# A change to a kernel

A Trainium2 kernel in raw Bass. Each change is traced through the code before it is run; then its result is given, and at the end why.

## The inputs

From the reference program:

~~~python
kernel_name = 'mk_adj_resnorm_d2_adj_r2_0dbd99'
~~~

The reference program's inputs, by name, type and shape:

~~~text
x: float32 [128, 128, 128]
adj: float32 [128, 128]
L0_gnn_Wg0: float32 [128, 128]
L0_gnn_bg0: float32 [128]
L0_gnn_Wg1: float32 [128, 128]
L0_gnn_bg1: float32 [128]
L0_gnn_Wih: float32 [4, 512, 128]
L0_gnn_Whh: float32 [4, 512, 128]
L0_gnn_bih: float32 [4, 512]
L0_gnn_bhh: float32 [4, 512]
L1_gnn_Wq: float32 [128, 128]
L1_gnn_bq: float32 [128]
L1_gnn_Wk: float32 [128, 128]
L1_gnn_bk: float32 [128]
L1_gnn_Wv: float32 [128, 128]
L1_gnn_bv: float32 [128]
L1_gnn_Wo: float32 [128, 128]
L1_gnn_bo: float32 [128]
L1_gnn_alpha: float32 []
L1_gnn_gamma: float32 []
~~~

## The kernel

This version passes the check below. Parts that the changes do not touch are left out, as marked.

~~~python
from contextlib import ExitStack
import concourse.bass as bass
from concourse import mybir
F32 = mybir.dt.float32
F32R = mybir.dt.float32r
ALU = mybir.AluOpType
ACT = mybir.ActivationFunctionType
AX = mybir.AxisListType
NB, T, D = 128, 128, 128
GB, QB = 16, 4
NG, NQ = NB // GB, GB // QB
QW = QB * T
GW = GB * T
MAX_SKIP = 4
EPS = 1e-5
MASKED = -1e30
SCALE = float(D) ** -0.5
GI, GF, GG, GO = range(4)
STEPS = ([(1, 0, 0), (4, 0, 0), (1, 1, 0), (4, 0, 1), (1, 2, 0), (4, 0, 2), (1, 3, 0), (4, 0, 3)]
         + [(2, c, s) for s in range(2) for c in range(2)]
         + [(3, c, s) for s in range(3) for c in range(2)])
NCHUNK = {1: 4, 2: 2, 3: 2, 4: 1}
NSTEP = len(STEPS)
FILL = [
# ... lines 25 to 43 left out
START = [
# ... lines 45 to 52 left out
DRAIN = [
# ... lines 54 to 72 left out
END = [
# ... lines 74 to 79 left out
    [],
    [("OUT", 3, 2)],
    [], [], [], [], [], [], [], [], [], [],
]
LOOP_FIRST, LOOP_ROUNDS = 3, 2
def fill(it):
    return {-1: START, NG: DRAIN, NG + 1: END}.get(it, FILL)
def order(it):
    return [job for slot in fill(it) for job in slot]
EARLY, LATE = range(2)
ACT_PARTS = {"AGG1": [("hi", 0, LATE)], "PROJ1": [("hi", 1, EARLY)], "AGG2": [("hi", 0, LATE)],
             "PROJ2": [("hi", 1, EARLY)], "LN1": [("norm", 1, LATE)], "OUT": [("norm", 1, LATE)],
             "XT": [("hi", 0, LATE)], "KQ": [("hi", 0, LATE), ("shift", 2, EARLY)],
             "VAL": [("hi", 0, LATE)], "SCORE": [("exp", 1, EARLY)], "PT": [("hi", 0, LATE)],
             "PV": [("hi", 1, EARLY)]}
DVE_PARTS = {"AGG1": [("lo", 0, LATE)], "PROJ1": [("sum", 0, LATE), ("lo", 1, EARLY)],
# ... lines 96 to 99 left out
POOL_PARTS = {"AGG1": [("split", -3, LATE)], "LN1": [("norm", 0, LATE)], "KQ": [("prepare", 0, LATE)],
              "SCORE": [("norm", 1, LATE)], "OUT": [("norm", 0, LATE)]}
SP_PARTS = {"AGG1": [("load", -4, LATE)], "OUT": [("load", 1, LATE), ("store", 2, LATE)]}
def due(parts, it, k, when=LATE):
    found = []
    for later in range(3, -5, -1):
        step, wrap = (k - later) % NSTEP, -((k - later) // NSTEP)
        slots = fill(it - wrap if isinstance(it, int) else None)
        first = sum(len(slot) for slot in slots[:step])
        for n, (stage, _, _) in enumerate(slots[step]):
            found += [(first + n, wrap, part) for part, steps, at in parts.get(stage, [])
                      if steps == later and at == when]
    return found
def graph_resnorm_kernel(nc, x, adj, Wg0, bg0, Wg1, bg1, Wih, Whh, bih, bhh,
                         Wq, bq, Wk, bk, Wv, bv, Wo, bo, alpha, gamma, out):
    with ExitStack() as ctx:
        def sb(name, cols, dt=F32, rows=128):
            return ctx.enter_context(nc.sbuf_tensor(name, [rows, cols], dt))
        def sem(name):
            return ctx.enter_context(nc.semaphore(name))
        def quad(ap):
            return ap.rearrange("p (b t) -> p b t", b=QB)
        def spread(ap):
            return ap.unsqueeze(1).to_broadcast([128, QB, 128])
        gate_bank = [ctx.enter_context(nc.psum_tensor(f"gate_bank{i}", [128, 512], F32)) for i in range(4)]
        side_bank = [ctx.enter_context(nc.psum_tensor(f"side_bank{i}", [128, 512], F32)) for i in range(4)]
        ident = sb("ident", 128)
# ... lines 127 to 141 left out
        minus_half = sb("minus_half", 8)
# ... lines 143 to 145 left out
        neg_half = sb("neg_half", 4)
# ... lines 147 to 155 left out
        final = [sb(f"final{n}", GW) for n in range(2)]
# ... lines 157 to 160 left out
        x1 = sb("x1", GW)
        stats1 = sb("stats1", NQ * QB * 6)
        stats2 = sb("stats2", NQ * QB * 6)
        moments = sb("moments", 8 * 4)
        factors1 = sb("factors1", NQ * 2 * QB)
        factors2 = sb("factors2", NQ * 2 * QB)
# ... lines 167 to 178 left out
        refined = sb("refined", QW)
        refined_parts = [sb(f"refined_{h}", QW, F32R) for h in ("hi", "lo")]
        y2 = [sb(f"y2_{n}", QW) for n in range(NQ)]
        const_loaded = sem("const_loaded")
        lstm_loaded = sem("lstm_loaded")
        setup_pe = sem("setup_pe")
        weights_transposed = sem("weights_transposed")
        weights_hi = sem("weights_hi")
        weights_lo = sem("weights_lo")
        setup_dve = sem("setup_dve")
        setup_pool = sem("setup_pool")
        xg_loaded = [sem(f"xg_loaded{q}") for q in range(NQ)]
        x1_loaded = [sem(f"x1_loaded{q}") for q in range(NQ)]
        y2_stored = [sem(f"y2_stored{q}") for q in range(NQ)]
        gate_ready = [sem(f"gate_ready{i}") for i in range(4)]
# ... lines 194 to 210 left out
        y1_factors = sem("y1_factors")
        y2_factors = sem("y2_factors")
        x1_ready = sem("x1_ready")
# ... lines 214 to 222 left out
        y2_ready = sem("y2_ready")
        def f32(ap):
            return ap.bitcast(F32)
        def wait(eng, s, value):
            if not isinstance(value, int) or value > 0:
                eng.wait_ge(s, value)
        def nth(group, q):
            return group * NQ + (q + 1)
        def counted(it, f):
            if isinstance(it, int):
                return f(it)
            first = f(LOOP_FIRST)
            rate = f(LOOP_FIRST + 1) - first
            assert all(f(LOOP_FIRST + n) == first + n * rate for n in range(2 * LOOP_ROUNDS))
            return it * rate + (first - LOOP_FIRST * rate)
        def quad_stats(stats, q, b):
            at = (q * QB + b) * 6
            return stats[:, at:at + 6]
        def bat(ap, b):
            return ap[:, b * 128:(b + 1) * 128]
        def entry(job):
            it, _, place, wrap = job
            return order(it - wrap if isinstance(it, int) else None)[place]
        def group_of(job):
            it, _, _, wrap = job
            return it - (wrap + entry(job)[2])
        def parity_of(job):
            _, parity, _, wrap = job
            return (parity - wrap - entry(job)[2]) % 2
        def in_range(group):
            return not isinstance(group, int) or 0 <= group < NG
        def present(job):
            return in_range(group_of(job))
        def find(job, stage, q, groups_back=0):
            it, parity, _, wrap = job
            behind = wrap + entry(job)[2] + groups_back
            for w in range(-1, 4):
                jobs = order(it - w if isinstance(it, int) else None)
                if (stage, q, behind - w) in jobs:
                    return it, parity, jobs.index((stage, q, behind - w)), w
            return None
        def jobs_before(it, place):
            return sum(1 for t in range(-1, it + 1) for n, (_, _, lag) in enumerate(order(t))
                       if 0 <= t - lag < NG and (t < it or n < place))
        def turn(job):
            it, _, place, wrap = job
            bank = jobs_before((it if isinstance(it, int) else LOOP_FIRST) - wrap, place) % 4
            return bank, counted(it, lambda t: jobs_before(t - wrap, place) // 4)
        def products_done(eng, job):
            bank, before = turn(job)
            wait(eng, side_ready[bank], before + 1)
        def bank_read(eng, job):
            bank, before = turn(job)
            wait(eng, side_read[bank], before + 1)
        def step_group(it, k):
            return it - (STEPS[k][0] == 4)
        def has_step(it, k):
            return in_range(step_group(it, k))
        def steps_before(it, k, kind=lambda step: True):
            return counted(it, lambda t: sum(
                1 for u in range(0, t + 1) for n, step in enumerate(STEPS)
                if kind(step) and has_step(u, n) and (u < t or n < k)))
        def is_split(step):
            return step != (4, 0, 3)
        def splits_before(it, k):
            return steps_before(it, k, is_split)
        def gate_uses(it, gate, k):
            return steps_before(it, k, lambda step: gate != GF or step[2] > 0)
        def lane(p, chunk):
            return {1: 0, 4: 1}.get(p, chunk)
        def cell_of(p, chunk):
            return packed(cell[:, lane(p, chunk) * 512:(lane(p, chunk) + 1) * 512], p)
        def window(tile, p, chunk, s):
            nb = GB // NCHUNK[p]
            nw = T // p
            return tile[:, chunk * nb * T:(chunk + 1) * nb * T].rearrange(
                "h (b t) -> h b t", b=nb)[:, :, s:s + p * (nw - 1) + 1:p]
        def packed(tile, p):
            nb = GB // NCHUNK[p]
            nw = T // p
            return tile[:, 0:nb * nw].rearrange("h (b w) -> h b w", b=nb)
        def gate_tile(it, k, gate):
            turn_of = steps_before(it if isinstance(it, int) else LOOP_FIRST, k) % 2
            at = (turn_of * 4 + gate) * 512
            return gates[:, at:at + 512]
        def w_index(p, gate):
            return (p - 1) * 4 + gate
        raw_ih, raw_hh = final[1], x1
        raw = gates
        raw_at = {n: raw[:, i * 128:(i + 1) * 128] for i, n in enumerate(
            ("adj", "Wq", "Wk", "Wv", "Wo", "Wg0", "Wg1", "bg0", "bg1", "bo"))}
        transposed = raw[:, 1280:1792]
        adjT_f, wqT, wkT, wvT = (transposed[:, i * 128:(i + 1) * 128] for i in range(4))
        bq_wide = raw[:, 1792:1920]
# ... lines 317 to 324 left out
        row_sum, parent, keep, row_const = (columns[:, i:i + 1] for i in range(5, 9))
        bih_rows = raw[0:16, 2816:2944]
        bhh_rows = raw[0:16, 2944:3072]
        N_CONST = 15
        (PE_TRANSPOSED, PE_FOLDED, PE_SHIFTS, PE_MIXT, PE_OUTBIAS) = range(1, 6)
        PE_BIAS = 6
        LSTM_JOBS = [("ih", 1), ("ih", 2), ("hh", 2), ("ih", 3), ("hh", 3), ("ih", 4), ("hh", 4)]
        GATE_PARTS = [(0, 2, 0.5), (2, 3, 1.0), (3, 4, 0.5)]
        DVE_TRANSPOSED, DVE_WIDE = 1, 4
        def lstm_scale(kind, p, s):
            return s if kind == "ih" and p == 1 else 0.5 * s
        def lstm_dst(kind, p, half_index):
            w, base = (wih, (p - 1) * 4) if kind == "ih" else (whh, (p - 2) * 4)
            return w[half_index][:, base * 128:(base + 4) * 128]
        DVE_AP = 9
        DVE_MIXT = 10
        DVE_SHIFT_ROWS = 11
        DVE_BIAS_ROWS = 12
        SETUP_DVE = 35
        def weights_due(it, k):
            if isinstance(it, int) and (it, k) == (-1, 4):
                return [0]
            return [k] if isinstance(it, int) and it == 0 and 1 <= k < len(LSTM_JOBS) else []
        block = ctx.enter_context(nc.Block())
        def iterations(eng, body):
            for it in range(-1, LOOP_FIRST):
                body(it, it % 2)
            with eng.Fori(0, LOOP_ROUNDS) as pair:
                body(pair * 2 + LOOP_FIRST, LOOP_FIRST % 2)
                body(pair * 2 + (LOOP_FIRST + 1), (LOOP_FIRST + 1) % 2)
            for it in range(LOOP_FIRST + 2 * LOOP_ROUNDS, NG + 2 + 1):
                body(it, it % 2)
        x_quads = x.rearrange("(n b) t d -> n t b d", b=QB)
        out_quads = out.rearrange("(n b) t d -> n t b d", b=QB)
        @block.sync
        def _(sp):
            def load_const(dst, src):
                sp.dma_start(dst, src).then_inc(const_loaded, 16)
            with nc.allow_non_contiguous_dma(reason="bias columns, 4 bytes each"):
                load_const(raw_at["adj"], adj)
                for name, w in (("Wq", Wq), ("Wk", Wk), ("Wv", Wv), ("Wo", Wo), ("Wg0", Wg0), ("Wg1", Wg1)):
                    load_const(raw_at[name], w)
                for name, b in (("bg0", bg0), ("bg1", bg1), ("bo", bo)):
                    load_const(raw_at[name], b.rearrange("(a d) -> a d", a=1).to_broadcast([128, 128]))
                for col, b in ((bq_col, bq), (bk_col, bk), (bv_col, bv)):
                    load_const(col, b.rearrange("(d a) -> d a", a=1))
                for col, b in ((alpha_col, alpha), (gamma_col, gamma)):
                    load_const(col, b.rearrange("(a d) -> a d", a=1).to_broadcast([128, 1]))
                for q in range(NQ):
                    sp.dma_start(quad(xg[:, q * QW:(q + 1) * QW]), x_quads[q]).then_inc(xg_loaded[q], 16)
                sp.dma_start(raw_ih[:].rearrange("r (g h) -> r g h", g=16),
                             Wih.rearrange("p (g r) h -> r (p g) h", g=4)).then_inc(lstm_loaded, 16)
                sp.dma_start(raw_hh[:].rearrange("r (g h) -> r g h", g=16),
                             Whh.rearrange("p (g r) h -> r (p g) h", g=4)).then_inc(lstm_loaded, 16)
                sp.dma_start(bih_rows, bih.rearrange("p (g h) -> (p g) h", g=4)).then_inc(lstm_loaded, 16)
                sp.dma_start(bhh_rows, bhh.rearrange("p (g h) -> (p g) h", g=4)).then_inc(lstm_loaded, 16)
            def body(it, parity):
                for k in range(NSTEP):
                    if isinstance(it, int) and (it, k) == (0, 12):
                        sp.wait_ge(weights_lo, 3 * len(LSTM_JOBS))
                        for q in range(NQ):
                            sp.dma_start(quad(x1[:, q * QW:(q + 1) * QW]), x_quads[q]).then_inc(x1_loaded[q], 16)
                    for place, wrap, part in due(SP_PARTS, it, k):
                        job = (it, parity, place, wrap)
                        stage, q, _ = entry(job)
                        g = group_of(job)
                        cols = slice(q * QW, (q + 1) * QW)
                        if not present(job):
                            continue
                        if stage == "AGG1":
                            if isinstance(g, int) and g == 0:
                                continue
                            wait(sp, x_split, nth(g - 1, q))
                            sp.dma_start(quad(xg[:, cols]), x_quads[g * NQ + q]).then_inc(xg_loaded[q], 16)
                        elif part == "load":
                            if not in_range(g + 1):
                                continue
                            bank_read(sp, job)
                            sp.dma_start(quad(x1[:, cols]), x_quads[(g + 1) * NQ + q]).then_inc(x1_loaded[q], 16)
                        else:
                            wait(sp, y2_ready, nth(g, q))
                            sp.dma_start(out_quads[g * NQ + q], quad(y2[q][:])).then_inc(y2_stored[q], 16)
            iterations(sp, body)
            for q in range(NQ):
                sp.wait_ge(y2_stored[q], 16 * NG)
        @block.gpsimd
        def _(pool):
            pool.memset(minus_half[:], -0.5).then_inc(setup_pool, 1)
            pool.memset(one[:], 1.0).then_inc(setup_pool, 1)
            pool.memset(inv_d[:], 1.0 / D).then_inc(setup_pool, 1)
            pool.memset(eps[:], EPS).then_inc(setup_pool, 1)
            pool.memset(neg_half[:], -0.5).then_inc(setup_pool, 1)
            pool.memset(ident[:], 0.0).then_inc(setup_pool, 1)
            pool.wait_ge(setup_pool, 6)
            pool.affine_select(out=ident[:], in_=ident[:], compare_op=ALU.not_equal, fill=1.0,
                               base=0, pattern=[[-1, 128]], channel_multiplier=1).then_inc(setup_pool, 1)
            chain_length = 5
            norms = [0]
            def body(it, parity):
                if isinstance(it, int) and it == LOOP_FIRST + 2 * LOOP_ROUNDS:
                    norms[0] += (LOOP_ROUNDS - 1) * 2 * 2 * NQ
                def step(ins, n):
                    ins.then_inc(pool_step, 1)
                    done = norms[0] * chain_length + n
                    if not isinstance(it, int):
                        done = it * (2 * NQ * chain_length) + (done - (LOOP_FIRST + (parity != LOOP_FIRST % 2)) * 2 * NQ * chain_length)
                    pool.wait_ge(pool_step, done)
                def norm_factors(stats, q, factors, ready):
                    st = stats[:, q * QB * 6:(q + 1) * QB * 6].rearrange("p (b s) -> p b s", s=6)
                    m = moments[:].rearrange("p (k b) -> p k b", b=QB)
                    pair = moments[:, 0:8].rearrange("p (k b) -> p b k", b=QB)
                    tt = pool.tensor_tensor
                    tt(m[:, 4], st[:, :, 2], st[:, :, 5], ALU.add)
                    step(tt(pair, st[:, :, 1:5:3], minus_half[:].rearrange("p (b k) -> p b k", b=QB), ALU.mult), 1)
                    tt(m[:, 5], m[:, 4], inv_d[:], ALU.mult)
                    tt(m[:, 2], m[:, 0], m[:, 1], ALU.add)
                    step(tt(m[:, 3], m[:, 0], m[:, 1], ALU.subtract), 2)
                    tt(m[:, 4], m[:, 5], eps[:], ALU.add)
                    step(tt(m[:, 6], m[:, 3], m[:, 3], ALU.mult), 3)
                    step(tt(m[:, 7], m[:, 4], m[:, 6], ALU.add), 4)
                    step(tt(factors[:, q * 8:q * 8 + 4], m[:, 7], neg_half[:], ALU.pow), 5)
                    tt(factors[:, q * 8 + 4:q * 8 + 8], m[:, 2], factors[:, q * 8:q * 8 + 4],
                       ALU.mult).then_inc(ready, 1)
                    norms[0] += 1
                def split_x(job, q):
                    g = group_of(job)
                    n = q % 2
                    src = xg[:, q * QW:(q + 1) * QW]
                    wait(pool, xg_loaded[q], 16 * (g + 1))
                    before = find(job, "AGG1", (q - 2) % NQ, int(q < 2))
                    if before and present(before):
                        bank_read(pool, before)
                    pool.tensor_tensor(xs[n][0][:], src, one[:].to_broadcast([128, QW]), ALU.mult).then_inc(x_hi, 1)
                    wait(pool, x_hi, nth(g, q))
                    pool.tensor_tensor(xs[n][1][:], src, f32(xs[n][0][:]), ALU.subtract).then_inc(x_split, 1)
                for k in range(NSTEP):
                    for place, wrap, part in due(POOL_PARTS, it, k):
# ... lines 462 to 464 left out
                        if not present(job):
                            continue
                        if stage == "AGG1":
                            split_x(job, q)
                        elif stage == "LN1":
                            wait(pool, y1_stats, nth(g, q))
                            norm_factors(stats1, q, factors1, y1_factors)
                        elif stage == "KQ":
                            src = x1[:, q * QW:(q + 1) * QW]
                            wait(pool, x1_ready, nth(g, q))
                            wait(pool, row_ready, nth(g, q) - 1)
                            pool.tensor_tensor(quad(row_product[:]), quad(src), spread(query_row[:]),
                                               ALU.mult).then_inc(row_product_ready, 1)
                            wait(pool, y2_stored[q], 16 * g)
                            pool.tensor_tensor(quad(y2[q][:]), quad(src), spread(out_bias[:]),
                                               ALU.add).then_inc(y2_base, 1)
                        elif stage == "SCORE":
                            wait(pool, exp_inverse, nth(g, q))
                            pool.tensor_tensor(quad(prob[:]), quad(expo[:]),
                                               exp_inv[:].unsqueeze(2).to_broadcast([128, QB, 128]),
                                               ALU.mult).then_inc(prob_ready, 1)
                        else:
                            wait(pool, y2_stats, nth(g, q))
                            norm_factors(stats2, q, factors2, y2_factors)
            iterations(pool, body)
        @block.scalar
        def _(act):
            def copy(dst, src, **kw):
                return act.activation(dst, src, ACT.Copy, **kw)
            def split_weights(j):
                kind, p = LSTM_JOBS[j]
                act.wait_ge(weights_transposed, j + 1)
                for a, b, s in GATE_PARTS:
                    copy(lstm_dst(kind, p, 0)[:, a * 128:b * 128], gate_bank[GF][:, a * 128:b * 128],
                         scale=lstm_scale(kind, p, s)).then_inc(weights_hi, 1)
            def side_part(job, part):
                stage, q, _ = entry(job)
                bank = side_bank[turn(job)[0]][:]
                g = group_of(job)
                h2 = [tile[:, q * QW:(q + 1) * QW] for tile in state[parity_of(job)]]
                done = act_hi.get(stage)
                if stage in ("AGG1", "AGG2", "XT", "VAL", "PT"):
                    dst = {"AGG1": agg1, "AGG2": agg2, "XT": x1T[q % 2], "VAL": value[q % 2], "PT": probT}[stage]
                    products_done(act, job)
                    copy(dst[0][:], bank).then_inc(done, 1)
                elif stage in ("LN1", "OUT"):
                    tile, factors, known, ready = (
                        (x1[:, q * QW:(q + 1) * QW], factors1, y1_factors, x1_ready) if stage == "LN1"
                        else (y2[q], factors2, y2_factors, y2_ready))
                    wait(act, known, nth(g, q))
                    for b in range(QB):
                        at = q * 8 + b
                        ins = act.activation(bat(tile, b), bat(tile, b), ACT.Identity,
                                             scale=factors[:, at:at + 1], bias=factors[:, at + 4:at + 5])
                    ins.then_inc(ready, 1)
                elif stage == "KQ" and part == "shift":
                    wait(act, row_product_ready, nth(g, q))
                    for b in range(QB):
                        ins = copy(bat(row_product, b), bat(row_product, b),
                                   accum_out=row_shift[:, q * QB + b:q * QB + b + 1])
                    ins.then_inc(row_ready, 1)
                elif stage == "KQ":
                    products_done(act, job)
                    act.activation(query[0][:], bank, ACT.Identity, bias=key_bias[:, 0:1]).then_inc(done, 1)
                elif stage in ("PROJ1", "PROJ2"):
                    bank_read(act, job)
                    src, dst = (sum1[:], h1[0][:]) if stage == "PROJ1" else (sum2[:], h2[0])
                    act.activation(dst, src, ACT.Relu).then_inc(done, 1)
                elif part == "exp":
                    wait(act, score_max, nth(g, q))
                    for b in range(QB):
                        ins = act.activation(bat(expo, b), bat(score, b), ACT.Exp, bias=neg_max[:, b:b + 1],
                                             accum_out=exp_sum[:, b:b + 1])
                    ins.then_inc(exp_ready, 1)
                else:
                    bank_read(act, job)
                    copy(refined_parts[0][:], refined[:]).then_inc(done, 1)
            def side_parts(it, parity, k, when):
                for place, wrap, part in due(ACT_PARTS, it, k, when):
                    if present((it, parity, place, wrap)):
                        side_part((it, parity, place, wrap), part)
            def body(it, parity):
                for k, (p, c, s) in enumerate(STEPS):
                    if has_step(it, k):
                        for gate in (GI, GG, GF, GO):
                            if gate == GF and s == 0:
                                continue
                            wait(act, gate_ready[gate], gate_uses(it, gate, k) + 1)
                            act.activation(packed(gate_tile(it, k, gate), p), packed(gate_bank[gate], p), ACT.Tanh,
                                           bias=gate_bias[:, w_index(p, gate):w_index(p, gate) + 1]
                                           ).then_inc(gate_read[gate], 1)
                    side_parts(it, parity, k, EARLY)
                    if has_step(it, k):
                        wait(act, cell_ready, steps_before(it, k) + 1)
                        act.activation(packed(cell_tanh, p), cell_of(p, c), ACT.Tanh, scale=0.5
                                       ).then_inc(cell_tanh_ready, 1)
                    side_parts(it, parity, k, LATE)
                    for j in weights_due(it, k):
                        split_weights(j)
            iterations(act, body)
        @block.vector
        def _(dve):
            count = [0]
            def done(ins):
                count[0] += 1
                ins.then_inc(setup_dve, 1)
            def own():
                dve.wait_ge(setup_dve, count[0])
            ts, tt, stt, cp = dve.tensor_scalar, dve.tensor_tensor, dve.scalar_tensor_tensor, dve.tensor_copy
            dve.wait_ge(const_loaded, 16 * N_CONST)
            dve.wait_ge(setup_pe, PE_TRANSPOSED)
            done(cp(transposed, side_bank[0][:]))
            done(cp(bq_wide, bq_col.to_broadcast([128, 128])))
# ... lines 578 to 625 left out
            done(ts(mask_bias[:], mask_bias[:], row_const, None, ALU.add))
            dve.wait_ge(setup_pe, PE_OUTBIAS)
            done(cp(out_bias[:], gate_bank[0][:, 0:128]))
            dve.wait_ge(setup_pe, PE_BIAS)
            done(ts(gate_bias[:], gate_bank[1][:, 0:16], 0.5, None, ALU.mult))
            own()
            done(cp(gate_bias[:, 2:16:4], gate_bank[1][:, 2:16:4]))
            assert count[0] == SETUP_DVE, count[0]
            def split_weights(j):
                kind, p = LSTM_JOBS[j]
                dve.wait_ge(weights_hi, 3 * (j + 1))
                for a, b, s in GATE_PARTS:
                    cols = slice(a * 128, b * 128)
                    stt(out=lstm_dst(kind, p, 1)[:, cols], in0=gate_bank[GF][:, cols],
                        scalar=lstm_scale(kind, p, s), in1=f32(lstm_dst(kind, p, 0)[:, cols]),
                        op0=ALU.mult, op1=ALU.subtract).then_inc(weights_lo, 1)
            def side_part(job, part):
                stage, q, _ = entry(job)
                number, _ = turn(job)
                bank = side_bank[number][:]
                read = side_read[number]
                g = group_of(job)
                h2 = [tile[:, q * QW:(q + 1) * QW] for tile in state[parity_of(job)]]
                if stage in ("AGG1", "AGG2", "XT", "VAL", "PT"):
                    dst = {"AGG1": agg1, "AGG2": agg2, "XT": x1T[q % 2], "VAL": value[q % 2], "PT": probT}[stage]
                    wait(dve, act_hi[stage], nth(g, q))
                    tt(dst[1][:], bank, f32(dst[0][:]), ALU.subtract).then_inc(read, 1)
                elif stage == "KQ":
                    wait(dve, act_hi[stage], nth(g, q))
                    stt(out=query[1][:], in0=bank, scalar=key_bias[:, 0:1], in1=f32(query[0][:]),
                        op0=ALU.add, op1=ALU.subtract).then_inc(read, 1)
                elif stage in ("PROJ1", "PROJ2"):
                    total, const = (sum1, bias1) if stage == "PROJ1" else (sum2, bias2)
# ... lines 659 to 720 left out
            def new_hidden(it, k, parity):
                p, c, s = STEPS[k]
                to = packed(gate_tile(it, k, GO), p)
                parity = (parity - (p == 4)) % 2
                kept = s == p - 1
                full = window(final[parity], p, c, s) if kept else packed(fresh, p)
                count = steps_before(it, k) + 1
                wait(dve, gate_read[GO], gate_uses(it, GO, k) + 1)
                wait(dve, cell_tanh_ready, count)
                stt(out=full, in0=to, scalar=1.0, in1=packed(cell_tanh, p), op0=ALU.add, op1=ALU.mult
                    ).then_inc(h_full, 1)
                if not is_split((p, c, s)):
                    return
                hi, lo = ((window(t, p, c, s) for t in state[parity]) if kept
                          else (packed(t, p) for t in hidden[lane(p, c)]))
                wait(dve, h_full, count)
                cp(hi, full).then_inc(h_hi, 1)
                wait(dve, h_hi, splits_before(it, k) + 1)
                tt(lo, full, f32(hi), ALU.subtract).then_inc(h_split, 1)
            def side_parts(it, parity, k, when):
                for place, wrap, part in due(DVE_PARTS, it, k, when):
                    if present((it, parity, place, wrap)):
                        side_part((it, parity, place, wrap), part)
            def body(it, parity):
                for k in range(NSTEP):
                    if has_step(it, k):
                        new_cell(it, k)
                    side_parts(it, parity, k, EARLY)
                    if has_step(it, k):
                        new_hidden(it, k, parity)
                    side_parts(it, parity, k, LATE)
                    for j in weights_due(it, k):
                        split_weights(j)
            iterations(dve, body)
        @block.tensor
        def _(pe):
            def mm(dst, lhsT, rhs, start, stop):
                return nc.tensor.matmul(dst, lhsT, rhs, start=start, stop=stop)
            pe.wait_ge(const_loaded, 16 * N_CONST)
            pe.wait_ge(setup_pool, 7)
            for i, name in enumerate(("adj", "Wq", "Wk", "Wv")):
                ins = nc.tensor.transpose(bat(side_bank[0], i), raw_at[name], ident[:])
            ins.then_inc(setup_pe, 1)
            pe.wait_ge(setup_dve, DVE_WIDE)
            mm(side_bank[3][:, 128:256], bk_wide, wqT, True, True)
            mm(side_bank[1][:, 0:128], adjT_f, raw_at["bg0"], True, True)
            mm(side_bank[1][:, 128:256], raw_at["bg1"], adjT_f, True, True)
            mm(side_bank[1][:, 256:384], wqT, wkT, True, True)
            mm(side_bank[1][:, 384:512], wvT, raw_at["Wo"], True, True).then_inc(setup_pe, 1)
            mm(side_bank[2][:, 0:128], bv_wide, raw_at["Wo"], True, True)
            mm(side_bank[2][:, 128:129], wkT, bq_col, True, True)
            mm(side_bank[2][:, 130:131], bq_wide, bk_col, True, True).then_inc(setup_pe, 1)
            pe.wait_ge(setup_dve, DVE_AP)
            nc.tensor.transpose(side_bank[3][:, 0:128], mixing, ident[:]).then_inc(setup_pe, 1)
            pe.wait_ge(setup_dve, DVE_SHIFT_ROWS)
            mm(gate_bank[0][:, 0:128], mixT_f, shift_rows, True, True).then_inc(setup_pe, 1)
            pe.wait_ge(setup_dve, DVE_BIAS_ROWS)
            nc.tensor.transpose(gate_bank[1][:, 0:16], bih_rows, ident[0:16, 0:16]).then_inc(setup_pe, 1)
            pe.wait_ge(setup_dve, SETUP_DVE)
            def transpose_weights(j):
                kind, p = LSTM_JOBS[j]
                if j > 0:
                    pe.wait_ge(weights_lo, 3 * j)
                src = raw_ih if kind == "ih" else raw_hh
                for gate in range(4):
                    ins = nc.tensor.transpose(bat(gate_bank[GF], gate), bat(src, w_index(p, gate)), ident[:])
                ins.then_inc(weights_transposed, 1)
            def three(dst, a, b, start, stop):
                mm(dst, a[0], b[0], start, False)
                mm(dst, a[0], b[1], False, False)
                return mm(dst, a[1], b[0], False, stop)
            def both(pair, cut):
                return [cut(t) for t in pair]
            def side_job(job):
                stage, q, _ = entry(job)
                number, before = turn(job)
                bank = side_bank[number]
                g = group_of(job)
                wait(pe, side_read[number], before)
                def per_batch(a, b_of):
                    for i in range(QB):
                        ins = three(bat(bank, i), both(a, lambda t: bat(t, i)), b_of(i), True, True)
                    return ins
                if stage == "AGG1":
                    wait(pe, x_split, nth(g, q))
                    ins = per_batch(xs[q % 2], lambda i: both(adjT, lambda t: t[:]))
                elif stage == "PROJ1":
                    bank_read(pe, find(job, "AGG1", q))
                    ins = per_batch(agg1, lambda i: both(wg0, lambda t: t[:]))
                elif stage == "AGG2":
                    wait(pe, h1_split, nth(g, q))
                    ins = per_batch(h1, lambda i: both(adjT, lambda t: t[:]))
                elif stage == "PROJ2":
                    bank_read(pe, find(job, "AGG2", q))
                    ins = three(bank[:], both(wg1, lambda t: t[:]), both(agg2, lambda t: t[:]), True, True)
                elif stage == "LN1":
                    wait(pe, h_full, steps_before(g + 1, STEPS.index((4, 0, 3))) + 1)
                    for i in range(QB):
                        ins = nc.tensor.transpose(bat(bank, i), bat(final[parity_of(job)], q * QB + i), ident[:])
                elif stage == "XT":
                    wait(pe, x1_ready, nth(g, q))
                    for i in range(QB):
                        ins = nc.tensor.transpose(bat(bank, i), bat(x1, q * QB + i), ident[:])
                elif stage == "KQ":
                    bank_read(pe, find(job, "XT", q))
                    ins = three(bank[:], both(kq, lambda t: t[:]), both(x1T[q % 2], lambda t: t[:]), True, True)
                elif stage == "VAL":
                    ins = per_batch(x1T[q % 2], lambda i: both(vo, lambda t: t[:]))
                elif stage == "SCORE":
                    bank_read(pe, find(job, "KQ", q))
                    ins = per_batch(query, lambda i: both(x1T[q % 2], lambda t: bat(t, i)))
                elif stage == "PT":
                    wait(pe, prob_ready, nth(g, q))
                    for i in range(QB):
                        ins = nc.tensor.transpose(bat(bank, i), bat(prob, i), ident[:])
                elif stage == "PV":
                    needed = {turn(ref)[0]: ref for ref in sorted(
                        (find(job, "PT", q), find(job, "VAL", q)), key=lambda ref: (-ref[3], ref[2]))}
                    for at, ref in needed.items():
                        if at != number:
                            bank_read(pe, ref)
                    ins = per_batch(probT, lambda i: both(value[q % 2], lambda t: bat(t, i)))
                else:
                    wait(pe, refined_split, nth(g, q))
                    ins = three(bank[:], both(mixT, lambda t: t[:]), both(refined_parts, lambda t: t[:]), True, True)
                ins.then_inc(side_ready[number], 1)
            def lstm_step(it, k, parity):
                p, c, s = STEPS[k]
                used = [g for g in (GI, GG, GF, GO) if g != GF or s > 0]
                own_state = state[(parity - (p == 4)) % 2]
                if isinstance(it, int) and step_group(it, k) == 0:
                    kind = "ih" if s == 0 else "hh"
                    pe.wait_ge(weights_lo, 3 * (LSTM_JOBS.index((kind, p)) + 1))
                if p == 1:
                    wait(pe, h2_split, nth(it, c))
                elif p == 4:
                    wait(pe, h_split, splits_before(it, 0))
                else:
                    end = (1, 2 * c + 1, 0) if p == 2 else (2, c, 1)
                    wait(pe, h_split, splits_before(it, STEPS.index(end)) + 1)
                inputs = both(own_state, lambda t: window(t, p, c, s))
                for gate in used:
                    at = w_index(p, gate)
                    wait(pe, gate_read[gate], gate_uses(it, gate, k))
                    ins = three(packed(gate_bank[gate], p), both(wih, lambda t: bat(t, at)), inputs, True, s == 0)
                    if s == 0:
                        ins.then_inc(gate_ready[gate], 1)
                if s > 0:
                    wait(pe, h_split, splits_before(it, STEPS.index((p, c, s - 1))) + 1)
                    for gate in used:
                        at = (p - 2) * 4 + gate
                        three(packed(gate_bank[gate], p), both(whh, lambda t: bat(t, at)),
                              both(hidden[lane(p, c)], lambda t: packed(t, p)), False, True).then_inc(gate_ready[gate], 1)
            def body(it, parity):
                for k in range(NSTEP):
                    if has_step(it, k):
                        lstm_step(it, k, parity)
                    slots = fill(it if isinstance(it, int) else None)
                    first = sum(len(slot) for slot in slots[:k])
                    for place in range(first, first + len(slots[k])):
                        if present((it, parity, place, 0)):
                            side_job((it, parity, place, 0))
                    for j in weights_due(it, k):
                        transpose_weights(j)
            iterations(pe, body)
_INS = ['x', 'adj', 'L0_gnn_Wg0', 'L0_gnn_bg0', 'L0_gnn_Wg1', 'L0_gnn_bg1', 'L0_gnn_Wih', 'L0_gnn_Whh',
        'L0_gnn_bih', 'L0_gnn_bhh', 'L1_gnn_Wq', 'L1_gnn_bq', 'L1_gnn_Wk', 'L1_gnn_bk', 'L1_gnn_Wv',
        'L1_gnn_bv', 'L1_gnn_Wo', 'L1_gnn_bo', 'L1_gnn_alpha', 'L1_gnn_gamma']
def kernel(**inputs):
    import numpy as _np
# ... lines 891 to 895 left out
    for name in _INS:
        a = _np.ascontiguousarray(inputs[name]).reshape(_np.shape(inputs[name]) or (1,))
        arrays[f"in_{name}_dram"] = a
        args.append(nc.dram_tensor(f"in_{name}_dram", a.shape, _mybir.dt.from_np(a.dtype), kind="ExternalInput").ap())
    args.append(nc.dram_tensor("out_0_dram", (NB, T, D), F32, kind="ExternalOutput").ap())
# ... lines 901 to 904 left out
~~~

## The check

Each version is built for the chip and then run in the instruction-level simulator with its race detector on. The run must end, and the outputs must be finite and agree with the reference within bounds. A version can fail by a data race, a semaphore race, a deadlock, NaN or inf, wrong values, a read of memory that it has not written, or a refusal by the build. The simulator fills memory that was never written with NaN and refuses most reads of bytes that still belong to an earlier tile.

## Change 1, to the kernel above

~~~diff
--- before.py
+++ after.py
@@ -83,7 +83,7 @@
 ]
 LOOP_FIRST, LOOP_ROUNDS = 3, 2
 def fill(it):
-    return {-1: START, NG: DRAIN, NG + 1: END}.get(it, FILL)
+    return {NG: DRAIN, NG + 1: END}.get(it, FILL)
 def order(it):
     return [job for slot in fill(it) for job in slot]
 EARLY, LATE = range(2)
@@ -182,9 +182,7 @@
         const_loaded = sem("const_loaded")
         lstm_loaded = sem("lstm_loaded")
         setup_pe = sem("setup_pe")
-        weights_transposed = sem("weights_transposed")
-        weights_hi = sem("weights_hi")
-        weights_lo = sem("weights_lo")
+        setup_act = sem("setup_act")
         setup_dve = sem("setup_dve")
         setup_pool = sem("setup_pool")
         xg_loaded = [sem(f"xg_loaded{q}") for q in range(NQ)]
@@ -253,6 +251,9 @@
             return not isinstance(group, int) or 0 <= group < NG
         def present(job):
             return in_range(group_of(job))
+        def scalar_applies(job):
+            it, _, _, wrap = job
+            return isinstance(it, int) and it - wrap >= NG
         def find(job, stage, q, groups_back=0):
             it, parity, _, wrap = job
             behind = wrap + entry(job)[2] + groups_back
@@ -307,7 +308,7 @@
             return gates[:, at:at + 512]
         def w_index(p, gate):
             return (p - 1) * 4 + gate
-        raw_ih, raw_hh = final[1], x1
+        raw_ih, raw_hh = final
         raw = gates
         raw_at = {n: raw[:, i * 128:(i + 1) * 128] for i, n in enumerate(
             ("adj", "Wq", "Wk", "Wv", "Wo", "Wg0", "Wg1", "bg0", "bg1", "bo"))}
@@ -328,7 +329,8 @@
         N_CONST = 15
         (PE_TRANSPOSED, PE_FOLDED, PE_SHIFTS, PE_MIXT, PE_OUTBIAS) = range(1, 6)
         PE_BIAS = 6
-        LSTM_JOBS = [("ih", 1), ("ih", 2), ("hh", 2), ("ih", 3), ("hh", 3), ("ih", 4), ("hh", 4)]
+        PE_LSTM = 7
+        LSTM_JOBS = [("ih", 1), ("ih", 2), ("ih", 3), ("ih", 4), ("hh", 2), ("hh", 3), ("hh", 4)]
         GATE_PARTS = [(0, 2, 0.5), (2, 3, 1.0), (3, 4, 0.5)]
         DVE_TRANSPOSED, DVE_WIDE = 1, 4
         def lstm_scale(kind, p, s):
@@ -340,11 +342,7 @@
         DVE_MIXT = 10
         DVE_SHIFT_ROWS = 11
         DVE_BIAS_ROWS = 12
-        SETUP_DVE = 35
-        def weights_due(it, k):
-            if isinstance(it, int) and (it, k) == (-1, 4):
-                return [0]
-            return [k] if isinstance(it, int) and it == 0 and 1 <= k < len(LSTM_JOBS) else []
+        SETUP_DVE = 35 + 3 * len(LSTM_JOBS)
         block = ctx.enter_context(nc.Block())
         def iterations(eng, body):
             for it in range(-1, LOOP_FIRST):
@@ -378,12 +376,10 @@
                              Whh.rearrange("p (g r) h -> r (p g) h", g=4)).then_inc(lstm_loaded, 16)
                 sp.dma_start(bih_rows, bih.rearrange("p (g h) -> (p g) h", g=4)).then_inc(lstm_loaded, 16)
                 sp.dma_start(bhh_rows, bhh.rearrange("p (g h) -> (p g) h", g=4)).then_inc(lstm_loaded, 16)
+                for q in range(NQ):
+                    sp.dma_start(quad(x1[:, q * QW:(q + 1) * QW]), x_quads[q]).then_inc(x1_loaded[q], 16)
             def body(it, parity):
                 for k in range(NSTEP):
-                    if isinstance(it, int) and (it, k) == (0, 12):
-                        sp.wait_ge(weights_lo, 3 * len(LSTM_JOBS))
-                        for q in range(NQ):
-                            sp.dma_start(quad(x1[:, q * QW:(q + 1) * QW]), x_quads[q]).then_inc(x1_loaded[q], 16)
                     for place, wrap, part in due(SP_PARTS, it, k):
                         job = (it, parity, place, wrap)
                         stage, q, _ = entry(job)
@@ -418,34 +414,42 @@
             pool.wait_ge(setup_pool, 6)
             pool.affine_select(out=ident[:], in_=ident[:], compare_op=ALU.not_equal, fill=1.0,
                                base=0, pattern=[[-1, 128]], channel_multiplier=1).then_inc(setup_pool, 1)
-            chain_length = 5
-            norms = [0]
+            chain = [0]
+            chain_per_iteration = 2 * NQ * 6
             def body(it, parity):
                 if isinstance(it, int) and it == LOOP_FIRST + 2 * LOOP_ROUNDS:
-                    norms[0] += (LOOP_ROUNDS - 1) * 2 * 2 * NQ
-                def step(ins, n):
+                    chain[0] += (LOOP_ROUNDS - 1) * 2 * chain_per_iteration
+                def step(ins):
                     ins.then_inc(pool_step, 1)
-                    done = norms[0] * chain_length + n
+                    chain[0] += 1
+                    done = chain[0]
                     if not isinstance(it, int):
-                        done = it * (2 * NQ * chain_length) + (done - (LOOP_FIRST + (parity != LOOP_FIRST % 2)) * 2 * NQ * chain_length)
+                        first = LOOP_FIRST + (parity != LOOP_FIRST % 2)
+                        done = it * chain_per_iteration + (done - first * chain_per_iteration)
                     pool.wait_ge(pool_step, done)
-                def norm_factors(stats, q, factors, ready):
+                def normalise(job, stats, factors, known, tile, ready):
+                    q = entry(job)[1]
+                    factors = factors[:, q * 8:q * 8 + 8]
                     st = stats[:, q * QB * 6:(q + 1) * QB * 6].rearrange("p (b s) -> p b s", s=6)
                     m = moments[:].rearrange("p (k b) -> p k b", b=QB)
                     pair = moments[:, 0:8].rearrange("p (k b) -> p b k", b=QB)
                     tt = pool.tensor_tensor
                     tt(m[:, 4], st[:, :, 2], st[:, :, 5], ALU.add)
-                    step(tt(pair, st[:, :, 1:5:3], minus_half[:].rearrange("p (b k) -> p b k", b=QB), ALU.mult), 1)
+                    step(tt(pair, st[:, :, 1:5:3], minus_half[:].rearrange("p (b k) -> p b k", b=QB), ALU.mult))
                     tt(m[:, 5], m[:, 4], inv_d[:], ALU.mult)
                     tt(m[:, 2], m[:, 0], m[:, 1], ALU.add)
-                    step(tt(m[:, 3], m[:, 0], m[:, 1], ALU.subtract), 2)
+                    step(tt(m[:, 3], m[:, 0], m[:, 1], ALU.subtract))
                     tt(m[:, 4], m[:, 5], eps[:], ALU.add)
-                    step(tt(m[:, 6], m[:, 3], m[:, 3], ALU.mult), 3)
-                    step(tt(m[:, 7], m[:, 4], m[:, 6], ALU.add), 4)
-                    step(tt(factors[:, q * 8:q * 8 + 4], m[:, 7], neg_half[:], ALU.pow), 5)
-                    tt(factors[:, q * 8 + 4:q * 8 + 8], m[:, 2], factors[:, q * 8:q * 8 + 4],
-                       ALU.mult).then_inc(ready, 1)
-                    norms[0] += 1
+                    step(tt(m[:, 6], m[:, 3], m[:, 3], ALU.mult))
+                    step(tt(m[:, 7], m[:, 4], m[:, 6], ALU.add))
+                    rstd = factors[:, 0:4]
+                    step(tt(rstd, m[:, 7], neg_half[:], ALU.pow))
+                    if scalar_applies(job):
+                        tt(factors[:, 4:8], m[:, 2], rstd, ALU.mult).then_inc(known, 1)
+                    else:
+                        step(tt(quad(tile), quad(tile), m[:, 2].unsqueeze(2).to_broadcast([128, QB, 128]), ALU.add))
+                        tt(quad(tile), quad(tile), rstd.unsqueeze(2).to_broadcast([128, QB, 128]),
+                           ALU.mult).then_inc(ready, 1)
                 def split_x(job, q):
                     g = group_of(job)
                     n = q % 2
@@ -468,7 +472,7 @@
                             split_x(job, q)
                         elif stage == "LN1":
                             wait(pool, y1_stats, nth(g, q))
-                            norm_factors(stats1, q, factors1, y1_factors)
+                            normalise(job, stats1, factors1, y1_factors, x1[:, q * QW:(q + 1) * QW], x1_ready)
                         elif stage == "KQ":
                             src = x1[:, q * QW:(q + 1) * QW]
                             wait(pool, x1_ready, nth(g, q))
@@ -485,18 +489,17 @@
                                                ALU.mult).then_inc(prob_ready, 1)
                         else:
                             wait(pool, y2_stats, nth(g, q))
-                            norm_factors(stats2, q, factors2, y2_factors)
+                            normalise(job, stats2, factors2, y2_factors, y2[q][:], y2_ready)
             iterations(pool, body)
         @block.scalar
         def _(act):
             def copy(dst, src, **kw):
                 return act.activation(dst, src, ACT.Copy, **kw)
-            def split_weights(j):
-                kind, p = LSTM_JOBS[j]
-                act.wait_ge(weights_transposed, j + 1)
+            for j, (kind, p) in enumerate(LSTM_JOBS):
+                act.wait_ge(setup_pe, PE_LSTM + j)
                 for a, b, s in GATE_PARTS:
-                    copy(lstm_dst(kind, p, 0)[:, a * 128:b * 128], gate_bank[GF][:, a * 128:b * 128],
-                         scale=lstm_scale(kind, p, s)).then_inc(weights_hi, 1)
+                    copy(lstm_dst(kind, p, 0)[:, a * 128:b * 128], side_bank[j % 4][:, a * 128:b * 128],
+                         scale=lstm_scale(kind, p, s)).then_inc(setup_act, 1)
             def side_part(job, part):
                 stage, q, _ = entry(job)
                 bank = side_bank[turn(job)[0]][:]
@@ -508,6 +511,8 @@
                     products_done(act, job)
                     copy(dst[0][:], bank).then_inc(done, 1)
                 elif stage in ("LN1", "OUT"):
+                    if not scalar_applies(job):
+                        return
                     tile, factors, known, ready = (
                         (x1[:, q * QW:(q + 1) * QW], factors1, y1_factors, x1_ready) if stage == "LN1"
                         else (y2[q], factors2, y2_factors, y2_ready))
@@ -559,8 +564,6 @@
                         act.activation(packed(cell_tanh, p), cell_of(p, c), ACT.Tanh, scale=0.5
                                        ).then_inc(cell_tanh_ready, 1)
                     side_parts(it, parity, k, LATE)
-                    for j in weights_due(it, k):
-                        split_weights(j)
             iterations(act, body)
         @block.vector
         def _(dve):
@@ -630,15 +633,16 @@
             done(ts(gate_bias[:], gate_bank[1][:, 0:16], 0.5, None, ALU.mult))
             own()
             done(cp(gate_bias[:, 2:16:4], gate_bank[1][:, 2:16:4]))
+            for j, (kind, p) in enumerate(LSTM_JOBS):
+                for n, (a, b, s) in enumerate(GATE_PARTS):
+                    dve.wait_ge(setup_act, 3 * j + n + 1)
+                    if n == 0:
+                        dve.wait_ge(setup_act, 3 * (j + 1))
+                    cols = slice(a * 128, b * 128)
+                    done(stt(out=lstm_dst(kind, p, 1)[:, cols], in0=side_bank[j % 4][:, cols],
+                             scalar=lstm_scale(kind, p, s), in1=f32(lstm_dst(kind, p, 0)[:, cols]),
+                             op0=ALU.mult, op1=ALU.subtract))
             assert count[0] == SETUP_DVE, count[0]
-            def split_weights(j):
-                kind, p = LSTM_JOBS[j]
-                dve.wait_ge(weights_hi, 3 * (j + 1))
-                for a, b, s in GATE_PARTS:
-                    cols = slice(a * 128, b * 128)
-                    stt(out=lstm_dst(kind, p, 1)[:, cols], in0=gate_bank[GF][:, cols],
-                        scalar=lstm_scale(kind, p, s), in1=f32(lstm_dst(kind, p, 0)[:, cols]),
-                        op0=ALU.mult, op1=ALU.subtract).then_inc(weights_lo, 1)
             def side_part(job, part):
                 stage, q, _ = entry(job)
                 number, _ = turn(job)
@@ -749,8 +753,6 @@
                     if has_step(it, k):
                         new_hidden(it, k, parity)
                     side_parts(it, parity, k, LATE)
-                    for j in weights_due(it, k):
-                        split_weights(j)
             iterations(dve, body)
         @block.tensor
         def _(pe):
@@ -776,15 +778,15 @@
             mm(gate_bank[0][:, 0:128], mixT_f, shift_rows, True, True).then_inc(setup_pe, 1)
             pe.wait_ge(setup_dve, DVE_BIAS_ROWS)
             nc.tensor.transpose(gate_bank[1][:, 0:16], bih_rows, ident[0:16, 0:16]).then_inc(setup_pe, 1)
-            pe.wait_ge(setup_dve, SETUP_DVE)
-            def transpose_weights(j):
-                kind, p = LSTM_JOBS[j]
-                if j > 0:
-                    pe.wait_ge(weights_lo, 3 * j)
+            pe.wait_ge(setup_dve, SETUP_DVE - 3 * len(LSTM_JOBS))
+            for j, (kind, p) in enumerate(LSTM_JOBS):
+                if j >= 4:
+                    pe.wait_ge(setup_dve, SETUP_DVE - 3 * (len(LSTM_JOBS) - j + 3))
                 src = raw_ih if kind == "ih" else raw_hh
                 for gate in range(4):
-                    ins = nc.tensor.transpose(bat(gate_bank[GF], gate), bat(src, w_index(p, gate)), ident[:])
-                ins.then_inc(weights_transposed, 1)
+                    ins = nc.tensor.transpose(bat(side_bank[j % 4], gate), bat(src, w_index(p, gate)), ident[:])
+                ins.then_inc(setup_pe, 1)
+            pe.wait_ge(setup_dve, SETUP_DVE)
             def three(dst, a, b, start, stop):
                 mm(dst, a[0], b[0], start, False)
                 mm(dst, a[0], b[1], False, False)
@@ -848,9 +850,6 @@
                 p, c, s = STEPS[k]
                 used = [g for g in (GI, GG, GF, GO) if g != GF or s > 0]
                 own_state = state[(parity - (p == 4)) % 2]
-                if isinstance(it, int) and step_group(it, k) == 0:
-                    kind = "ih" if s == 0 else "hh"
-                    pe.wait_ge(weights_lo, 3 * (LSTM_JOBS.index((kind, p)) + 1))
                 if p == 1:
                     wait(pe, h2_split, nth(it, c))
                 elif p == 4:
@@ -880,8 +879,6 @@
                     for place in range(first, first + len(slots[k])):
                         if present((it, parity, place, 0)):
                             side_job((it, parity, place, 0))
-                    for j in weights_due(it, k):
-                        transpose_weights(j)
             iterations(pe, body)
 _INS = ['x', 'adj', 'L0_gnn_Wg0', 'L0_gnn_bg0', 'L0_gnn_Wg1', 'L0_gnn_bg1', 'L0_gnn_Wih', 'L0_gnn_Whh',
         'L0_gnn_bih', 'L0_gnn_bhh', 'L1_gnn_Wq', 'L1_gnn_bq', 'L1_gnn_Wk', 'L1_gnn_bk', 'L1_gnn_Wv',
~~~

### Trace

1. The diff, hunk by hunk.
 - `fill`: iteration -1 uses FILL instead of START.
 - Semaphores: `weights_transposed`, `weights_hi` and `weights_lo` go; `setup_act` comes.
 - `scalar_applies(job)`: new, true when `it - wrap >= NG` with an integer `it`.
 - `raw_ih, raw_hh = final` instead of `final[1], x1`.
 - `PE_LSTM = 7`; `LSTM_JOBS` reordered; `SETUP_DVE` = 35 + 21 = 56; `weights_due` gone.
 - SP: the first `x1` load moves into the preamble, without a wait.
 - Pool: `norm_factors` becomes `normalise`, which either increments `known` or applies the norm to the tile and increments `ready`; the `pool_step` counting changes.
 - ACT: weights split in setup from `side_bank[j % 4]`; LN1/OUT part returns early unless `scalar_applies`.
 - DVE: low weight parts in setup, counted by `done`.
 - PE: weight transposes in setup into `side_bank[j % 4]`; the `weights_lo` waits in `lstm_step` go.

2. Iteration -1 under FILL. FILL places each job at a lag, and `present` drops negative groups, so only lag -1 jobs run at -1. `jobs_before` uses the same `order`, so bank turns follow. Could the split part of an early AGG1 fall in iteration -2? Only if AGG1 sat in slots 0 to 2 with lag -1. The FILL lines are left out, so this stays undecided and carries no weight.

3. Setup weights, PE side. `setup_pe` stands at 6 after the bias transpose, so job j brings it to 7 + j, and ACT waits `PE_LSTM + j`. PE first waits `SETUP_DVE - 21` = 35, the old full DVE count, so every earlier setup read of the side banks by DVE is over. For j = 4 the wait is 56 - 3*(7-4+3) = 38, which is 35 plus job 0's three; j = 5 gives 41 and j = 6 gives 44. Bank 0 is rewritten only after job 0's DVE reads.

4. Setup weights, ACT against DVE on one bank. The Trainium skill's PSUM page says two engines on one bank and quadrant at once raise a collision. Can DVE read bank j while ACT still does? DVE waits `3 * (j + 1)` on `setup_act` at n = 0, so ACT has completed all three copies of job j; ACT's next copy is in bank (j+1) % 4. ACT reaches bank 0 again at `setup_pe` 11, which PE gives after 38. No collision.

5. Do the weights reach the LSTM in time without the `weights_lo` waits? PE has `pe.wait_ge(setup_dve, SETUP_DVE)` = 56 before its body, and DVE's 21 low parts each follow ACT's high parts. That covers both halves of `wih` and `whh`.

6. `final[0]` as raw storage. It is first overwritten by `new_hidden` in iteration 0 on DVE. DVE has by then waited `setup_act` 21, hence `setup_pe` 13, hence all PE reads of `raw_ih` and `raw_hh`. `x1` no longer holds raw weights, so its early load collides with nothing printed. The wait on `lstm_loaded` lies in left-out setup lines, and the old transposes also rested on it.

7. Pool chain count. In steady state there are 4 LN1 and 4 OUT norms of six steps: 48 = `2 * NQ * 6`. Loop body one has `first` 3 and body two `first` 4, so pair 0 waits the traced value and pair 1 that value plus 96. After the loop `chain[0] += (2 - 1) * 2 * 48` = 96. Later jobs count dynamically, 5 or 6 each. The counts agree.

8. `normalise` arithmetic. `m[:, 2]` is the negated mean, added to the tile, then `rstd` multiplies: the same value as scale `rstd` with bias `m2 * rstd`. The add is stepped before the multiply. All operands are in SBUF, which GpSimd may use. `y1_stats` and `y2_stats` precede the in-place write.

9. Who increments `known`? The new lines are:
 `if scalar_applies(job): tt(factors[:, 4:8], m[:, 2], rstd, ALU.mult).then_inc(known, 1)`
 `else: ... .then_inc(ready, 1)`.
 So `y1_factors` and `y2_factors` rise only for jobs whose fill iteration is 8 or more. Formerly every norm raised them.

10. What does ACT wait for? After the new `return`, the unchanged line is `wait(act, known, nth(g, q))`, with `nth` = g*4 + q + 1. Is there a compensating offset? The hunk stops at the `y2_ready` tuple, and the wait below it does not change. Take the printed END entry `("OUT", 3, 2)`: fill iteration 9, group 9 - 2 = 7, so `scalar_applies` is true and ACT waits `y2_factors` >= nth(7, 3) = 32.

11. How high can `y2_factors` go? There are 32 OUT norms in all. Those with fill iteration below 8 now raise `y2_ready` instead. OUT follows LN1, which needs the (4, 0, 3) step of iteration g + 1, so OUT has lag at least 1; groups 0 to 4 at the least are placed before iteration 8 if lags stay within the printed 2. The count then ends at no more than about 8, against 32. The same shape holds for LN1 of group 7: at lag 1, `y1_factors` >= 29 is asked while at most a few increments exist.

12. Could another engine raise the factors semaphores? In the printed code only `norm_factors` did, and its replacement only in that branch; the left-out DVE side part could not be seen, but before the change the exact `nth` count was already met by Pool alone, so extra increments would have upset it.

13. Consequence. ACT stops at its first LN1 or OUT norm of fill iteration 8 or later. `y2_ready` then falls short of nth(7, 3), so SP's last store never starts and `sp.wait_ge(y2_stored[q], 16 * NG)` is never met. Sharing `x1_ready` and `y2_ready` between Pool and ACT at the hand-over raises a semaphore-race question, but the ACT increments lie behind the unmet wait and so never happen.

14. Weighing. Setup, bank reuse, chain counts and steady-state norms close. The wait in step 10 cannot be met on any schedule, and it comes in the drain. A hang is the forecast; an earlier fault in iteration -1 from unseen FILL slots is possible but would also most likely show as a stalled wait.

Verdict before the run: it deadlocks (chance of passing: 3 in 100).

### Result

The version deadlocked.

~~~text
DeadlockException: Deadlock detected!
simulate(): machine quiescent with 28 timeline(s) still parked — deadlock:
  core 0 I-11558: parked on SemWait { wait: SyncWait { sync_type: semaphore, id: 131, ant_name: Some("side_read1"), wait_mode: sem_ge_imm, wait_value: Some(84), wait_reg: None }, receive_overhead_ns: 29 }
  core 0 I-1573: parked on SemWait { wait: SyncWait { sync_type: semaphore, id: 164, ant_name: Some("exp_inverse"), wait_mode: sem_ge_imm, wait_value: Some(26), wait_reg: None }, receive_overhead_ns: 35 }
  core 0 I-3521: parked on SemWait { wait: SyncWait { sync_type: semaphore, id: 156, ant_name: Some("y1_factors"), wait_mode: sem_ge_imm, wait_value: Some(28), wait_reg: None }, receive_overhead_ns: 8 }
[cut]
~~~

## Trying a fix

Step 10 names the line: `wait(act, known, nth(g, q))`. The message's `y1_factors` wait for 28 is nth(6, 3), the all-groups count, although Pool now raises `known` only under `scalar_applies`. The same line serves `y2_factors`. ACT must count only its own norms, separately per stage.

~~~diff
--- before.py
+++ after.py
@@ -494,4 +494,5 @@
         @block.scalar
         def _(act):
+            applied = {"LN1": 0, "OUT": 0}
             def copy(dst, src, **kw):
                 return act.activation(dst, src, ACT.Copy, **kw)
@@ -517,5 +518,6 @@
                         (x1[:, q * QW:(q + 1) * QW], factors1, y1_factors, x1_ready) if stage == "LN1"
                         else (y2[q], factors2, y2_factors, y2_ready))
-                    wait(act, known, nth(g, q))
+                    applied[stage] += 1
+                    wait(act, known, applied[stage])
                     for b in range(QB):
                         at = q * 8 + b
~~~

Pool and ACT use the same predicate on the same jobs in the same stage order, so the n-th ACT wait meets the n-th Pool increment. Every such job has an integer `it`, hence the Python counter never runs in the hardware loop. The hand-over of `x1_ready` and `y2_ready` is ordered through `known`, after Pool's earlier increments. A race formerly hidden by the deadlock, or an unseen DVE wait on the factors, is the remaining risk, and looks small. Chance of passing: 84 in 100.

The patched version passed the check.

The pass confirms that a separate count per stage meets Pool's increments, and the check found no second fault behind the deadlock; the patched version was not run on a chip. The patch cures the fault and gives up neither an overlap nor a part of the change. One line serves LN1 and OUT, so no other printed place needs mending. The two counters were not tested apart.

## Why change 1 failed

The deciding rule, that a wait needs a reachable count, comes from the code and the message. Before the change the wait was sound, because `norm_factors` raised its `ready` argument, there `y1_factors` or `y2_factors`, on every norm. A chip would hang too (not run): the Trainium skill's page on debugging hangs lists unsatisfiable semaphore waits as a cause.

The trace in hindsight. The trace's verdict was right. Steps 9 to 11 decided it. Step 11 has one loose count: "groups 0 to 4 at the least" holds, but would leave up to 12 norms; g + 2 < 8 gives groups 0 to 5, and its bound of "about 8" needs that. Steps 10 and 11 worked OUT at 32 and LN1 at 29, while the run stopped at an earlier LN1 wait; the cause is the same.

Step 2's doubt about iteration -1 rested on left-out FILL lines; the run got far past it. Step 13's hand-over of `x1_ready` and `y2_ready` stands unaltered in the patched version, which met no race in the simulator.

To carry over. When a change makes some increments of a semaphore conditional, recount each wait on it over only the jobs that still increment it, starting with the first job that takes the conditional branch.
